# Final residual-and-layernorm block reworked: four buffer sets, smaller chunks, normalising step moved to the scalar engine

A Trainium2 kernel in raw Bass, reviewed for correctness before it was run.

## The reference

~~~python
import numpy as np
import jax
import jax.numpy as jnp
def _softmax(x, axis=-1):
    return jax.nn.softmax(x, axis=axis)
def _gelu(x):
    return jax.nn.gelu(x, approximate=True)
def _silu(x):
    return jax.nn.silu(x)
def _sigmoid(x):
    return jax.nn.sigmoid(x)
def _layernorm(x, axis=-1, eps=1e-05):
    m = jnp.mean(x, axis=axis, keepdims=True)
    v = jnp.var(x, axis=axis, keepdims=True)
    return (x - m) / jnp.sqrt(v + eps)
def _scatter_add(tgt, idx, src, axis=0):
    return tgt.at[idx].add(src)
def _segment_sum(src, seg, n):
    return jax.ops.segment_sum(src, seg, n)
kernel_name = 'mk_vit_tower_postln_d1_tok_img768_r4_0dd60a'
def setup_inputs(seed: int=0):
    np.random.seed(seed)
    _w = jnp.asarray
    def _rec_inputs():
        import jax
        import jax.numpy as jnp
        _rk = jax.random.key(seed)
        x = 127.472 + 73.6052 * jax.random.normal(jax.random.fold_in(_rk, 1), (64, 224, 224, 3), jnp.float32)
        return x
    x = _rec_inputs()
    def _L0_tok_setup():
        import jax, jax.numpy as jnp
        import numpy as np
        B, H, W_IMG, C = (128, 224, 224, 3)
        P = 16
        NP = H // P * (W_IMG // P)
        D = P * P * C
        PROJ = 192
        def _img2patch(images):
            b = images.shape[0]
            x = images.reshape(b, H // P, P, W_IMG // P, P, C)
            x = x.transpose(0, 1, 3, 2, 4, 5)
            return x.reshape(b, NP, D)
        key = jax.random.key(seed)
        k1, k2, k3, k4 = jax.random.split(key, 4)
        images = jax.random.uniform(k1, (B, H, W_IMG, C), dtype=jnp.float32) * 255.0
        W = jax.random.normal(k2, (D, PROJ), dtype=jnp.float32) * 0.02
        b = jnp.zeros((PROJ,), dtype=jnp.float32)
        class_token = jax.random.normal(k3, (PROJ,), dtype=jnp.float32) * 0.02
        pos_emb = jax.random.normal(k4, (NP + 1, PROJ), dtype=jnp.float32) * 0.02
        return {'images': images, 'W': W, 'b': b, 'class_token': class_token, 'pos_emb': pos_emb}
    _L0_tok_all = _L0_tok_setup()
    _L0_tok_in = {k: v for k, v in _L0_tok_all.items() if k in ('W', 'b', 'class_token', 'pos_emb')}
    del _L0_tok_all
    def _L0_attn_setup():
        import math
        import jax, jax.numpy as jnp
        import numpy as np
        B, T, C, NH = (2, 1024, 192, 12)
        HS = C // NH
        key = jax.random.key(seed)
        k1, k2, k3 = jax.random.split(key, 3)
        x = jax.random.normal(k1, (B, T, C), dtype=jnp.float32)
        w_attn = jax.random.normal(k2, (C, 3 * C), dtype=jnp.float32) * 0.02
        b_attn = jnp.zeros((3 * C,), dtype=jnp.float32)
        w_proj = jax.random.normal(k3, (C, C), dtype=jnp.float32) * 0.02
        b_proj = jnp.zeros((C,), dtype=jnp.float32)
        return {'x': x, 'w_attn': w_attn, 'b_attn': b_attn, 'w_proj': w_proj, 'b_proj': b_proj}
    _L0_attn_all = _L0_attn_setup()
    _L0_attn_in = {k: v for k, v in _L0_attn_all.items() if k in ('w_attn', 'b_attn', 'w_proj', 'b_proj')}
    del _L0_attn_all
    def _L0_ffn_setup():
        import jax, jax.numpy as jnp
        import numpy as np
        E = 8
        TOP_K = 2
        CAP_RATIO = 1.2
        key = jax.random.key(seed)
        k1, k2, k3, k4 = jax.random.split(key, 4)
        B, L, D, H = (2, 512, 192, 512)
        x = jax.random.normal(k1, (B, L, D), dtype=jnp.float32)
        Wg = jax.random.normal(k2, (D, E), dtype=jnp.float32) * 0.02
        W1 = jax.random.normal(k3, (E, D, 2 * H), dtype=jnp.float32) * 0.02
        W2 = jax.random.normal(k4, (E, H, D), dtype=jnp.float32) * 0.02
        return {'x': x, 'Wg': Wg, 'W1': W1, 'W2': W2}
    _L0_ffn_all = _L0_ffn_setup()
    _L0_ffn_in = {k: v for k, v in _L0_ffn_all.items() if k in ('Wg', 'W1', 'W2')}
    del _L0_ffn_all
    return {'x': x, 'L0_tok_W': _L0_tok_in['W'], 'L0_tok_b': _L0_tok_in['b'], 'L0_tok_class_token': _L0_tok_in['class_token'], 'L0_tok_pos_emb': _L0_tok_in['pos_emb'], 'L0_attn_w_attn': _L0_attn_in['w_attn'], 'L0_attn_b_attn': _L0_attn_in['b_attn'], 'L0_attn_w_proj': _L0_attn_in['w_proj'], 'L0_attn_b_proj': _L0_attn_in['b_proj'], 'L0_ffn_Wg': _L0_ffn_in['Wg'], 'L0_ffn_W1': _L0_ffn_in['W1'], 'L0_ffn_W2': _L0_ffn_in['W2']}
def reference(x, L0_tok_W, L0_tok_b, L0_tok_class_token, L0_tok_pos_emb, L0_attn_w_attn, L0_attn_b_attn, L0_attn_w_proj, L0_attn_b_proj, L0_ffn_Wg, L0_ffn_W1, L0_ffn_W2):
    import jax
    import jax.numpy as jnp
    def _L0_tok_ref(images, W, b, class_token, pos_emb):
        import jax, jax.numpy as jnp
        import numpy as np
        B, H, W_IMG, C = (128, 224, 224, 3)
        P = 16
        NP = H // P * (W_IMG // P)
        D = P * P * C
        PROJ = 192
        def _img2patch(images):
            b = images.shape[0]
            x = images.reshape(b, H // P, P, W_IMG // P, P, C)
            x = x.transpose(0, 1, 3, 2, 4, 5)
            return x.reshape(b, NP, D)
        x = images / 255.0
        patches = _img2patch(x)
        proj = jnp.einsum('bnd,de->bne', patches, W) + b
        cls = jnp.broadcast_to(class_token, (images.shape[0], 1, PROJ))
        emb = jnp.concatenate([cls, proj], axis=1) + pos_emb
        return emb
    def _L0_attn_ref(x, w_attn, b_attn, w_proj, b_proj):
        import math
        import jax, jax.numpy as jnp
        import numpy as np
        B, T, C, NH = (2, 1024, 192, 12)
        HS = C // NH
        Bx, Tx, Cx = x.shape
        qkv = x @ w_attn + b_attn
        q, k, v = jnp.split(qkv, 3, axis=-1)
        q = q.reshape(Bx, Tx, NH, HS).transpose(0, 2, 1, 3)
        k = k.reshape(Bx, Tx, NH, HS).transpose(0, 2, 1, 3)
        v = v.reshape(Bx, Tx, NH, HS).transpose(0, 2, 1, 3)
        att = jnp.einsum('bhqd,bhkd->bhqk', q, k) * (1.0 / math.sqrt(HS))
        causal = jnp.tril(jnp.ones((Tx, Tx), dtype=bool))
        att = jnp.where(causal[None, None, :, :], att, -jnp.inf)
        att = jax.nn.softmax(att, axis=-1)
        y = jnp.einsum('bhqk,bhkd->bhqd', att, v)
        y = y.transpose(0, 2, 1, 3).reshape(Bx, Tx, Cx)
        y = y @ w_proj + b_proj
        return y
    def _L0_ffn_ref(x, Wg, W1, W2):
        import jax, jax.numpy as jnp
        import numpy as np
        E = 8
        TOP_K = 2
        CAP_RATIO = 1.2
        B, L, D = x.shape
        H = W2.shape[1]
        xf = x.reshape(-1, D)
        N = xf.shape[0]
        capacity = int(CAP_RATIO * N / E)
        logits = xf @ Wg
        scores, idx = jax.lax.top_k(logits, TOP_K)
        weights = jax.nn.softmax(scores, axis=-1)
        xpad = jnp.concatenate([xf, jnp.zeros((1, D), xf.dtype)], axis=0)
        wpad_zero = jnp.zeros((1,), weights.dtype)
        out = jnp.zeros((N, D), x.dtype)
        for k in range(TOP_K):
            ik = idx[:, k]
            onehot = ik[:, None] == jnp.arange(E)[None, :]
            pos = jnp.cumsum(onehot, axis=0) - 1
            posk = jnp.take_along_axis(pos, ik[:, None], axis=1)[:, 0]
            keep = posk < capacity
            buf = jnp.full((E, capacity), N, dtype=jnp.int32)
            buf = buf.at[ik, posk].set(jnp.arange(N, dtype=jnp.int32), mode='drop')
            xg = xpad[buf]
            h = jnp.einsum('ecd,edh->ech', xg, W1)
            act = h[..., :H] * jax.nn.silu(h[..., H:])
            ye = jnp.einsum('ech,ehd->ecd', act, W2)
            wk = jnp.where(keep, weights[:, k], 0.0)
            w_buf = jnp.concatenate([wk, wpad_zero])[buf]
            out = out.at[buf.reshape(-1)].add((w_buf[..., None] * ye).reshape(E * capacity, D), mode='drop')
        return out.reshape(B, L, D)
    h = _L0_tok_ref(x, L0_tok_W, L0_tok_b, L0_tok_class_token, L0_tok_pos_emb)
    h = _layernorm(h + _L0_attn_ref(h, L0_attn_w_attn, L0_attn_b_attn, L0_attn_w_proj, L0_attn_b_proj), axis=-1)
    h = _layernorm(h + _L0_ffn_ref(h, L0_ffn_Wg, L0_ffn_W1, L0_ffn_W2), axis=-1)
    return h
_drawn_inputs = setup_inputs
def setup_inputs(seed=0):
    import zlib
    import numpy as np
    out = dict(_drawn_inputs(seed))
    spreads = {'L0_tok_b': (0.0, 0.1), 'L0_attn_b_attn': (0.0, 0.1), 'L0_attn_b_proj': (0.0, 0.1)}
    factors = {'L0_tok_class_token': 4.414, 'L0_ffn_Wg': 7.245, 'L0_ffn_W1': 8.0, 'L0_ffn_W2': 8.0}
    for name, (base, spread) in spreads.items():
        noise = np.random.default_rng([zlib.crc32(name.encode()), seed]).standard_normal(out[name].shape)
        drawn = base * np.exp(spread * noise) if base else spread * noise
        out[name] = jnp.asarray(drawn.astype(out[name].dtype))
    for name, factor in factors.items():
        out[name] = (out[name] * factor).astype(out[name].dtype)
    return out
~~~

## The kernel before

This version passed the check below.

Parts that the change does not touch are left out, as marked.

~~~python
from contextlib import ExitStack
import concourse.bass as bass
from concourse import mybir
F32 = mybir.dt.float32
F32R = mybir.dt.float32r
F16 = mybir.dt.float16
BF16 = mybir.dt.bfloat16
I32 = mybir.dt.int32
U32 = mybir.dt.uint32
ALU = mybir.AluOpType
ACT = mybir.ActivationFunctionType
AX = mybir.AxisListType
P = 128
B, T, C = 64, 197, 192
N = B * T
NH, HD = 12, 16
KT = 768 // P
C2 = C - P
NPAIR = B // 2
TI = T + 1
TP = 2 * TI
T1 = TI - P
STEPS = NH
NSTEP = NPAIR * STEPS
E, K2 = 8, 2
HID = 512
CAP = int(1.2 * N / E)
TILE3 = 3 * P
SEG = -(-CAP // TILE3) * TILE3
NSLOT = E * K2 * SEG
ROW = C + 2
FAR = 1.0e6
EPS = 1e-5
SCALE = HD ** -0.5
VW = HD + 1
HM = HID // P
WCOLS = 2 * 2 * HID + HM * C
NWORDS = 256
TRIES = 5
TILES = [(im, hf, im * TI + hf * P, T1 if hf else P) for im in range(2) for hf in range(2)]
REAL = [T - P if hf else P for _, hf, _, _ in TILES]
PIECES = [
# ... lines 43 to 50 left out
def stages_of(i):
    return tuple(k for k in (1, 2, 3, 4) if 0 <= i - (k - 1) < NPAIR)
def uses(bank, stages, before=None):
    names = [n for _, _, n, _ in PIECES]
    upto = names.index(before) if before else len(names)
    return sum(1 for _, st, _, b in PIECES[:upto] if b == bank and st in stages)
def uses_before(i, bank):
    if isinstance(i, int):
        return sum(uses(bank, stages_of(n)) for n in range(i))
    return i * uses(bank, (1, 3)) + (uses_before(2, bank) - 2 * uses(bank, (1, 3)))
def run_bodies(eng, body):
    for i in range(4):
        body(i, i // 2, i % 2, stages_of(i))
# ... lines 64 to 66 left out
    for i in range(NPAIR, NPAIR + 3):
        body(i, i // 2, i % 2, stages_of(i))
def wait(eng, sem, value):
    if not (isinstance(value, int) and value <= 0):
        eng.wait_ge(sem, value)
class Words:
    def __init__(self, eng, words):
        self.eng, self.words, self.n = eng, words, 0
    def wait(self, *waits):
        for sem, value in waits:
            wait(self.eng, sem, value)
        self.n += 1
        w = self.words
# ... lines 80 to 82 left out
class Banks:
# ... lines 84 to 88 left out
    def count(self, name):
        b = self.bank[name]
        return uses_before(self.i, b) + uses(b, self.stages, name)
    def wait_free(self, eng, name):
        wait(eng, self.drained[self.bank[name]], self.count(name))
    def wait_full(self, eng, name):
        wait(eng, self.full[self.bank[name]], self.count(name) + 1)
    def is_drained(self, name):
        return self.drained[self.bank[name]], self.count(name) + 1
    def wait_drained(self, eng, name):
        wait(eng, *self.is_drained(name))
class Chain:
    def __init__(self, eng, sem, base):
        self.eng, self.sem, self.base, self.n = eng, sem, base, 0
    def mark(self, ins):
        self.n += 1
        return ins.then_inc(self.sem, 1)
    def sync(self):
        wait(self.eng, *self.last())
    def last(self):
        return self.sem, self.base + self.n
def repeat(ap, n):
    s = list(ap.shape)
    return ap.unsqueeze(1).broadcast_to([s[0], n] + s[1:])
def attention_block(nc, d):
    with ExitStack() as ctx:
        def sb(name, shape, dt):
            return ctx.enter_context(nc.sbuf_tensor(name, shape, dt))
        def sem(name):
            return ctx.enter_context(nc.semaphore(name))
# ... lines 119 to 173 left out
        G = [ctx.enter_context(nc.psum_tensor(f"G{n}", [P, 512], F32)) for n in range(2)]
        PV = ctx.enter_context(nc.psum_tensor("PV", [P, 512], F32))
        MT = ctx.enter_context(nc.psum_tensor("MT", [P, 512], F32))
        S = ctx.enter_context(nc.psum_tensor("S", [P, 2, 512], F32))
        ST = ctx.enter_context(nc.psum_tensor("ST", [P, 2, 512], F32))
# ... lines 179 to 203 left out
        SETS = 18
        NCLEAR = E * K2 + 5
        READY = 6
# ... lines 207 to 213 left out
        @block.sync
        def _(sp):
            for dst, name in loads:
                sp.dma_start(dst[:], d[name]).then_inc(s_w, 16)
            def body(i, turn, par, stages):
                if 1 in stages:
                    if not isinstance(i, int) or i >= 2:
                        body_at(i - 2).wait_full(sp, "E1")
                    sp.dma_start(x[par][:], d["xt"][i]).then_inc(s_x[par], 16)
                if 3 in stages:
                    p = i - 2
                    sp.wait_ge(s_x1, p + 1)
                    for n, (im, hf, _, _) in enumerate(TILES):
                        sp.dma_start(d["x1"][bass.ds(p * (2 * T) + (im * T + hf * P), REAL[n]), :],
                                     pay[par][0:REAL[n], n, 2:2 + C]).then_inc(s_st1[par], 16)
            run_bodies(sp, body)
            for par in range(2):
                sp.wait_ge(s_st1[par], NPAIR // 2 * 4 * 16)
        @block.gpsimd
        def _(pool):
# ... lines 234 to 240 left out
            for n in range(2):
                pool.memset(vs[n][:, :, :, 0, HD:VW], 1.0).then_inc(s_const, 1)
                c = ROW - 1 if n == 0 else 1
                pool.memset(blank[:, n, :, c:c + 1], FAR).then_inc(s_blank, 1)
            def body(i, turn, par, stages):
                g = body_at(i)
                for s in range(STEPS):
                    n = (i - 1) * STEPS + s - 2
                    if (2 in stages or s < 2) and is_step(n):
                        b = s % 2
                        words.wait((s_exp, n + 1))
                        pool.affine_select(out=p32[b][:, :, 0:P], in_=p32[b][:, :, 0:P],
                                           compare_op=ALU.is_ge, fill=0.0, base=0,
# ... lines 254 to 260 left out
                    if s < 8 and 4 in stages:
                        p, o = i - 3, 1 - par
                        t, k = s // 2, s % 2
                        if s == 0:
                            words.wait((s_clear, 16 * NCLEAR), (s_slot, p + 1))
                        first = 2 if k == 0 else 0
                        pool.indirect_dma_start(
# ... lines 268 to 271 left out
                    if s == 7 and 3 in stages:
                        pool.wait_ge(s_var, i - 1)
                        pool.tensor_tensor(rstd[:], rstd[:], half[:], ALU.pow).then_inc(s_rstd, 1)
                    if s == 7 and 1 in stages:
                        g.wait_drained(pool, "E1")
# ... lines 277 to 280 left out
                if 1 in stages:
                    part, v3, r3 = v_parts(par)
                    pool.wait_ge(s_vhi, i * 2 + 1)
                    pool.tensor_tensor(r3, v3, part[0], ALU.subtract).then_inc(s_vstep, 1)
                    pool.wait_ge(s_vhi, i * 2 + 2)
                    pool.tensor_tensor(part[2], r3, part[1], ALU.subtract).then_inc(s_vsplit, 1)
            run_bodies(pool, body)
            for par in range(2):
                pool.wait_ge(s_sc[par], NPAIR // 2 * 8 * 16)
        @block.scalar
        def _(act):
            act.wait_ge(s_blank, 2)
            act.wait_ge(s_set, SETS)
            for e in range(E):
                for k in range(K2):
                    at = (e * K2 + k) * SEG
                    dst = d["lists"][at:at + SEG, :].rearrange("(p a t) c -> p a (t c)", p=P, t=TRIES)
                    src = blank[:, k].rearrange("p t c -> p (t c)")
                    act.dma_start(dst, repeat(src, SEG // P // TRIES)).then_inc(s_clear, 16)
            yd = d["y"].rearrange("(p t) c -> p (t c)", p=P)
            for q in range(4):
                dst = yd[:, q * 49 * C:(q + 1) * 49 * C].rearrange("p (a c) -> p a c", c=7 * C)
                act.dma_start(dst, repeat(zeros[:], 7)).then_inc(s_clear, 16)
            act.dma_start(yd[:, 196 * C:197 * C], zeros[:, 0:C]).then_inc(s_clear, 16)
            act.wait_ge(s_w, 16 * len(loads))
# ... lines 306 to 311 left out
            act.activation(wp_hi[:].rearrange("p a b -> p (a b)"), raw[:, a:], ACT.Copy)\
                .then_inc(s_whi, 1)
            def twice(dst, src):
                return act.activation(dst[:].rearrange("p t (a b) -> p t a b", a=2),
                                      src[:, :, P:C].unsqueeze(2).broadcast_to([P, 4, 2, C2]), ACT.Copy)
            def hi_pair(g, name, dst, sem_):
                g.wait_full(act, name)
                act.activation(dst, G[g.bank[name]][:, 0:TP], ACT.Copy).then_inc(sem_, 1)
            def body(i, turn, par, stages):
                g = body_at(i)
                for s in range(STEPS):
# ... lines 323 to 327 left out
                    if (2 in stages or s < 2) and is_step(n - 2):
                        b = s % 2
                        act.wait_ge(s_st, n - 1)
                        wait(act, s_plo, n - 3)
                        act.activation(p32[b][:, :, 0:TI], ST[:, :, 0:TI], ACT.Exp, scale=SCALE)
                        act.activation(p32[b][0:T1, :, TI:TI + T1], ST[0:T1, :, TI:TI + T1],
                                       ACT.Exp, scale=SCALE).then_inc(s_exp, 1)
                    if s == 2 and 1 in stages:
                        g.wait_drained(act, "E1")
                        twice(h_twice, h).then_inc(s_htwice, 1)
                    for name in g.pieces(s):
# ... lines 339 to 347 left out
                        elif name[:2] == "QK":
                            t = int(name[2:])
                            g.wait_full(act, name)
                            act.activation(qk_hi[t][:], src[:, 0:TP], ACT.Identity,
                                           bias=bqk[:, t:t + 1]).then_inc(s_hi1, 1)
                        elif name[:2] == "SL" and int(name[2:]) % 2 == 0:
                            g.wait_full(act, name)
# ... lines 355 to 372 left out
                    if (2 in stages or s < 2) and is_step(n - 2):
                        act.wait_ge(s_mask, n * 2 - 2)
                        wait(act, s_pv, n - 3)
                        act.activation(p_hi[s % 2][:], p32[s % 2][:], ACT.Copy).then_inc(s_phi, 1)
                if 1 in stages:
# ... lines 378 to 386 left out
        def _(pe):
            pe.wait_ge(s_w, 16 * len(loads))
            pe.wait_ge(s_const, READY)
            def turned(g, name, src, first, width=P):
                g.wait_free(pe, name)
                b = g.bank[name]
# ... lines 393 to 396 left out
            def five(out, lhs, rhs):
                for n in range(5):
                    mm = pe.matmul(out, lhs[n], rhs[n], start=(n == 0), stop=(n == 4))
                return mm
            def body(i, turn, par, stages):
                g = body_at(i)
                pb = 1 - par
                for s in range(STEPS):
# ... lines 405 to 407 left out
                    if 2 in stages:
                        if s == 0:
                            body_at(i - 1).wait_drained(pe, "SL10")
                            body_at(i - 1).wait_drained(pe, "SL11")
                        wait(pe, s_m, n)
                        for hh in range(2):
                            hp = slice(64 * hh, 64 * hh + 64)
# ... lines 415 to 422 left out
                    if (2 in stages or s < 1) and is_step(n - 1):
                        q = (s - 1) % 2
                        pe.wait_ge(s_m, n)
                        wait(pe, s_mrow, n - 1)
                        pe.transpose(MT[0:2, 0:P], rmax[q][:, 0, :], ident[:])
                        pe.transpose(MT[0:2, P:TI], rmax[q][0:T1, 1, :], ident[0:T1, 0:T1])\
                            .then_inc(s_mt, 1)
                    if (2 in stages or s < 2) and is_step(n - 2):
# ... lines 431 to 434 left out
                        pe.wait_ge(s_mrow, n - 1)
                        wait(pe, s_exp, n - 2)
                        for hh in range(2):
                            hp = slice(64 * hh, 64 * hh + 64)
# ... lines 439 to 443 left out
                            mm = pe.matmul(ST[0:T1, hh, TI:TI + T1], row2[:, hh, 0:T1],
                                           row[:, P:TI], start=False, stop=True)
                        mm.then_inc(s_st, 1)
                    for name in g.pieces(s):
                        b = g.bank[name]
                        if name[0] == "E":
                            if name == "E0":
                                pe.wait_ge(s_x[par], (turn + 1) * 16)
                            g.wait_free(pe, name)
                            for hf in range(2):
# ... lines 454 to 544 left out
                    if (2 in stages or s < 3) and is_step(n - 3):
# ... lines 546 to 548 left out
                        pe.wait_ge(s_plo, n - 2)
                        wait(pe, s_pvt, n - 3)
                        if s3 == 0:
                            pe.wait_ge(s_vsplit, i - (0 if s >= 3 else 1))
# ... lines 553 to 567 left out
        def _(dve):
            dve.wait_ge(s_w, 16 * len(loads))
            dve.tensor_tensor(addend[:], postab[:], biastab[:], ALU.add).then_inc(s_const, 1)
            dve.wait_ge(s_whi, 2)
            a = 2 * 3 * C
# ... lines 573 to 580 left out
            D3 = 23
            def rest(src, hi, lo, rows):
                return dve.tensor_tensor(lo[rows], src[rows, 0:TP], hi[rows].bitcast(F32), ALU.subtract)
            def body(i, turn, par, stages):
                g = body_at(i)
                every, upper = slice(0, P), slice(C2, P)
# ... lines 587 to 589 left out
                for s in range(STEPS):
                    n = (i - 1) * STEPS + s
                    if 2 in stages:
                        dve.wait_ge(s_s, n + 1)
                        wait(dve, s_mt, n - 1)
                        q = s % 2
                        dve.tensor_reduce(rmax[q][:, 0, :], S[:, :, 0:P], AX.X, ALU.max, negate=True)
                        dve.tensor_reduce(rmax[q][0:T1, 1, :], S[0:T1, :, P:P + TI], AX.X, ALU.max,
                                          negate=True).then_inc(s_m, 1)
                    for name in g.pieces(s):
                        b = g.bank[name]
                        src = G[b]
                        if name[0] == "E":
                            g.wait_full(dve, name)
                            if name == "E0":
                                wait(dve, s_hb, i)
                            for hf in range(2):
                                t = 2 * int(name[1]) + hf
# ... lines 608 to 613 left out
                        elif name in ("TX0", "TX1", "TY0", "TY1"):
# ... lines 615 to 618 left out
                            else:
                                dve.wait_ge(s_hi3, p * 2 + (k + 1))
                                hi, lo = (y0_hi, y0_lo) if k == 0 else (y1, y1)
                            rest(src, hi, lo, every if k == 0 else upper).then_inc(drained[b], 1)
                        elif name[:2] == "QK":
                            t = int(name[2])
# ... lines 625 to 635 left out
                        elif name[0] == "V":
                            g.wait_full(dve, name)
                            wait(dve, s_vsplit, i)
                            for hf in range(2):
                                t = 2 * int(name[1]) + hf
# ... lines 641 to 645 left out
                        elif name[:2] == "PR":
                            g.wait_full(dve, name)
                            wait(dve, s_hb, i - 1)
                            for hf in range(2):
                                t = 2 * int(name[2]) + hf
# ... lines 651 to 655 left out
                            if name == "PR1":
# ... lines 657 to 660 left out
                                ch.mark(ins)
                                words.wait(ch.last())
                                for t in range(4):
                                    ins = dve.bn_aggr(mv[:, t, :], stats[:, t, :])
                                ch.mark(ins)
                                ch.sync()
                                dve.tensor_scalar(rstd[:], mv[:, :, 1], EPS, None, ALU.add)\
                                    .then_inc(s_var, 1)
                        elif name == "LG":
                            g.wait_full(dve, name)
                            lv = src[:, 0:4 * E].rearrange("p (a b e) -> p a b e", b=2, e=E)
                            dst = logit[:].rearrange("p (a b) e -> p a b e", b=2)
                            dve.tensor_copy(dst[:, :, 0], lv[:, :, 0])
                            dve.tensor_copy(dst[0:T1, :, 1], lv[0:T1, :, 1]).then_inc(drained[b], 1)
                            words.wait(g.is_drained("LG"))
                            for t in range(4):
                                ins = dve.max(top[:, t, :], logit[:, t, :])
                            ch.mark(ins)
                            words.wait(ch.last())
                            for t in range(4):
                                ins = dve.max_index(topi[:, t, :], top[:, t, :], logit[:, t, :])
# ... lines 682 to 731 left out
                    if s == 7 and 3 in stages:
                        if not isinstance(i, int) or p >= 2:
                            dve.wait_ge(s_st1[par], (turn - 1) * 4 * 16)
                            dve.wait_ge(s_sc[par], (turn - 1) * 8 * 16)
                        dve.wait_ge(s_rstd, p + 1)
                        for t in range(4):
                            ins = dve.tensor_scalar(pb[:, t, 2:2 + C], r[:, t, :], mv[:, t, 0:1],
# ... lines 739 to 745 left out
                    if (2 in stages or s < 3) and is_step(n - 3):
# ... lines 747 to 749 left out
                        if j3 == 0:
                            wait(dve, s_y, (i - 1 if s >= 3 else i - 2) * 2 + im3)
                        for hf, rows in ((0, P), (1, T1)):
                            v = PV[0:rows, hf * P:hf * P + 6 * VW]\
# ... lines 754 to 769 left out
def expert_block(nc, d):
    CPE = K2 * SEG // TILE3
    NC2 = 2 * CPE
    W1C = 2 * 2 * HID
    with ExitStack() as ctx:
        def sb(name, shape, dt):
            return ctx.enter_context(nc.sbuf_tensor(name, shape, dt))
        def sem(name):
            return ctx.enter_context(nc.semaphore(name))
# ... lines 779 to 797 left out
        XT = [ctx.enter_context(nc.psum_tensor(f"XT{n}", [P, 512], F32)) for n in range(2)]
        UP = [ctx.enter_context(nc.psum_tensor(f"UP{n}", [P, 512], F32)) for n in range(2)]
        GT = [ctx.enter_context(nc.psum_tensor(f"GT{n}", [P, 512], F32)) for n in range(2)]
        Y = [ctx.enter_context(nc.psum_tensor(f"Y{n}", [P, 512], F32)) for n in range(2)]
# ... lines 802 to 826 left out
        @block.sync
        def _(sp):
            sp.dma_start(ident[:], d["ident"]).then_inc(s_id, 16)
            for e in range(2):
                sp.dma_start(raw[e][:], d["wexp"][e]).then_inc(s_raw[e], 16)
            chunk_rows = d["lists"].rearrange("(n p t) c -> n p t c", p=P, t=3)
            with sp.Fori(0, E // 2) as it:
                for cc in range(NC2):
                    if cc < 2:
                        sp.wait_ge(s_split, it * NC2 + cc if cc else it * NC2)
                    else:
                        sp.wait_ge(s_split, it * NC2 + (cc - 1))
                    sp.dma_start(rows[cc % 2][:], chunk_rows[it * NC2 + cc])\
                        .then_inc(s_rows[cc % 2], 16)
                    if cc % CPE == 2:
                        e = cc // CPE
                        sp.wait_ge(s_wlo, it * 20 + 10 * (e + 1))
                        sp.dma_start(raw[e][:], d["wexp"][it * 2 + (e + 2)]).then_inc(s_raw[e], 16)
        @block.gpsimd
        def _(pool):
# ... lines 847 to 853 left out
            def scatter(it, cc, t):
                n = 3 * cc + t
                words.wait((s_yout, it * (3 * NC2) + (n + 1)))
                q = 3 * (cc % 2) + t
                pool.indirect_dma_start(
# ... lines 859 to 861 left out
            def columns_twice(it, cc):
                q, (x0, _, _) = cc % 2, layout(cc)
                words.wait((s_rows[q], it * (NC2 // 2 * 16) + 16 * (cc // 2 + 1)),
                      (s_xt, it * NC2 + max(cc - 1, 0)))
                pool.tensor_copy(twice[q][:].rearrange("p t (a b) -> p t a b", a=2),
                                 rows[q][:, :, x0 + P:x0 + C].unsqueeze(2).broadcast_to([P, 3, 2, C2]))\
                    .then_inc(s_twice, 1)
            with pool.Fori(0, E // 2) as it:
                columns_twice(it, 0)
                for cc in range(NC2):
# ... lines 872 to 874 left out
                    if j == 0:
                        pool.wait_ge(s_raw[e], (it + (1 if e else 2)) * 16)
                    words.wait((s_ug, it * (4 * NC2) + 4 * cc))
                    src, hi, _ = parts(j, e)
                    pool.tensor_copy(hi, src).then_inc(s_whi, 1)
# ... lines 880 to 887 left out
        def _(pe):
            pe.wait_ge(s_id, 16)
            def turn_rows(it, cc):
# ... lines 891 to 897 left out
                mm.then_inc(s_xt, 1)
            def first(it, cc, m):
                n, q, e = 4 * cc + m, cc % 2, cc // CPE
                if m == 0:
# ... lines 902 to 948 left out
        def _(act):
# ... lines 950 to 953 left out
            def y_lo(it, cc, t):
                n = 3 * cc + t
                act.wait_ge(s_y, it * (3 * NC2) + (n + 1))
                act.activation(ylo[n % 2][:], Y[n % 2][:, C:2 * C], ACT.Copy,
                               scale=wt[cc % 4][:, t:t + 1]).then_inc(s_ylo, 1)
            def hidden_hi(it, cc, m):
                act.wait_ge(s_a, it * (4 * NC2) + (4 * cc + m + 1))
                act.activation(a_hi[cc % 2][:, m], a32[m % 2][:], ACT.Copy).then_inc(s_ahi, 1)
            with act.Fori(0, E // 2) as it:
                rows_hi(it, 0)
                for cc in range(NC2):
                    for m in range(HM):
                        act.wait_ge(s_ug, it * (4 * NC2) + (4 * cc + m + 1))
                        act.activation(gate[m % 2][:], GT[m % 2][:, 0:TILE3], ACT.Silu).then_inc(s_gate, 1)
                        if cc and m < 3:
                            y_lo(it, cc - 1, m)
                        if m:
                            hidden_hi(it, cc, m - 1)
                        if m == 1 and cc + 1 < NC2:
                            rows_hi(it, cc + 1)
                    hidden_hi(it, cc, HM - 1)
# ... lines 975 to 977 left out
        def _(dve):
            def split_piece(k, j, e):
                dve.wait_ge(s_whi, k)
                src, hi, lo = parts(j, e)
                dve.tensor_tensor(lo, src, hi.bitcast(F32), ALU.subtract).then_inc(s_wlo, 1)
            for j in range(10):
                split_piece(j + 1, j, 0)
            def rows_lo(it, cc):
                q, (x0, w, to) = cc % 2, layout(cc)
                dve.wait_ge(s_rows[q], it * (NC2 // 2 * 16) + 16 * (cc // 2 + 1))
                if cc >= 4:
                    for t in range(3):
                        dve.wait_ge(s_out[3 * q + t], it * (NC2 // 2 * 16) + 16 * (cc // 2 - 1))
                else:
                    for t in range(3):
                        dve.wait_ge(s_out[3 * q + t], it * (NC2 // 2 * 16))
                dve.tensor_copy(wt[cc % 4][:], rows[q][:, :, w])
                dve.tensor_copy(target[cc % 4][:], rows[q][:, :, to])
                dve.wait_ge(s_xhi, it * (2 * NC2) + (2 * cc + 2))
                dve.tensor_tensor(x0_lo[q][:], XT[0][:, 0:TILE3], x0_hi[q][:].bitcast(F32), ALU.subtract)
                dve.tensor_tensor(x1[q][C2:P, :], XT[1][C2:P, 0:TILE3], x1[q][C2:P, :].bitcast(F32),
                                  ALU.subtract).then_inc(s_split, 1)
            def y_out(it, cc, t):
                n, q = 3 * cc + t, 3 * (cc % 2) + t
                dve.wait_ge(s_ylo, it * (3 * NC2) + (n + 1))
                dve.wait_ge(s_out[q], it * (NC2 // 2 * 16) + 16 * (cc // 2)) if cc >= 2 else \
                    dve.wait_ge(s_out[q], it * (NC2 // 2 * 16))
                dve.scalar_tensor_tensor(out=yout[q][:], in0=Y[n % 2][:, 0:C], scalar=wt[cc % 4][:, t:t + 1],
                                         in1=ylo[n % 2][:], op0=ALU.mult, op1=ALU.add).then_inc(s_yout, 1)
            def hidden_lo(it, cc, m):
                dve.wait_ge(s_ahi, it * (4 * NC2) + (4 * cc + m + 1))
                dve.tensor_tensor(a_lo[cc % 2][:, m], a32[m % 2][:], a_hi[cc % 2][:, m].bitcast(F32),
                                  ALU.subtract).then_inc(s_alo, 1)
            with dve.Fori(0, E // 2) as it:
                rows_lo(it, 0)
                for cc in range(NC2):
                    for m in range(HM):
                        dve.wait_ge(s_alo, it * (4 * NC2) + max(4 * cc + m - 1, 0))
                        dve.wait_ge(s_gate, it * (4 * NC2) + (4 * cc + m + 1))
                        dve.tensor_tensor(a32[m % 2][:], UP[m % 2][:, 0:TILE3], gate[m % 2][:], ALU.mult)\
                            .then_inc(s_a, 1)
                        if cc and m < 3:
                            y_out(it, cc - 1, m)
                        if m:
                            hidden_lo(it, cc, m - 1)
                        if m == 1 and cc + 1 < NC2:
                            rows_lo(it, cc + 1)
                    split_piece(it * 20 + (10 + cc + 1), cc % CPE, 1 - cc // CPE)
                    hidden_lo(it, cc, HM - 1)
                for t in range(3):
                    y_out(it, NC2 - 1, t)
def last_block(nc, d, out):
    TPP = 7
    NCH = N // (P * TPP)
    REST = N - NCH * P * TPP
    with ExitStack() as ctx:
        def sb(name, shape, dt):
            return ctx.enter_context(nc.sbuf_tensor(name, shape, dt))
        def sem(name):
            return ctx.enter_context(nc.semaphore(name))
        a = [sb(f"t_x{n}", [P, TPP, C], F32) for n in range(2)]
        y0 = [sb(f"t_y0_{n}", [P, TPP, C], F32) for n in range(2)]
        y1 = [sb(f"t_y1_{n}", [P, TPP, C], F32) for n in range(2)]
        o = [sb(f"t_o{n}", [P, TPP, C], F32) for n in range(2)]
        stats = [sb(f"t_stats{n}", [P, TPP, 6], F32) for n in range(2)]
        mv = [sb(f"t_mv{n}", [P, TPP, 2], F32) for n in range(2)]
        rstd = [sb(f"t_rstd{n}", [P, TPP], F32) for n in range(2)]
        half = sb("t_half", [P, TPP], F32)
        word_v = sb("t_word", [1, NWORDS], F32)
        s_in = [sem("t_loaded0"), sem("t_loaded1")]
        s_half, s_sum, s_all = sem("t_half_ready"), sem("first_sum"), sem("sum_ready")
        s_stat, s_mv, s_var, s_rstd = sem("t_stats"), sem("t_mean"), sem("t_variance"), sem("t_rstd")
        s_o = sem("t_out_ready")
        s_st = [sem("t_stored0"), sem("t_stored1")]
        block = ctx.enter_context(nc.Block())
        def views(ap, first):
            return ap[first:first + NCH * P * TPP, :].rearrange("(n p t) c -> n p t c", p=P, t=TPP)
        x_v, y0_v, y1_v, out_v = (views(ap, f) for ap, f in
                                  ((d["x1"], 0), (d["y"], 0), (d["y"], N), (out, 0)))
        def chunks(eng, body):
            for c in range(2):
                body(c, c // 2, c % 2, P, TPP)
            with eng.Fori(1, NCH // 2) as it:
                for par in range(2):
                    body(it * 2 + par, it, par, P, TPP)
            body(NCH, NCH // 2, 0, REST, 1)
        @block.sync
        def _(sp):
            def body(c, turn, par, rows, t):
                wait(sp, s_o, c - 1)
                for dst, v, ap, f in ((a, x_v, d["x1"], 0), (y0, y0_v, d["y"], 0), (y1, y1_v, d["y"], N)):
                    src = v[c] if rows == P else ap[f + N - REST:f + N, :].unsqueeze(1)
                    sp.dma_start(dst[par][0:rows, 0:t, :], src).then_inc(s_in[par], 16)
            chunks(sp, body)
        @block.gpsimd
        def _(pool):
            pool.memset(half[:], -0.5).then_inc(s_half, 1)
            pool.memset(word_v[:], 0.0).then_inc(s_half, 1)
            pool.wait_ge(s_half, 2)
            def body(c, turn, par, rows, t):
                pool.wait_ge(s_in[par], (turn + 1) * 48)
                pool.tensor_tensor(a[par][0:rows, 0:t], a[par][0:rows, 0:t], y0[par][0:rows, 0:t],
                                   ALU.add).then_inc(s_sum, 1)
                if not isinstance(c, int) or c:
                    power(c - 1, 1 - par, P, TPP)
            def power(c, par, rows, t):
                pool.wait_ge(s_var, c + 1)
                pool.tensor_tensor(rstd[par][0:rows, 0:t], rstd[par][0:rows, 0:t], half[0:rows, 0:t],
                                   ALU.pow).then_inc(s_rstd, 1)
            chunks(pool, body)
            power(NCH, 0, REST, 1)
        @block.vector
        def _(dve):
            words = Words(dve, word_v)
            def finish(c, turn, par, rows, t):
                dve.wait_ge(s_rstd, c + 1)
                wait(dve, s_st[par], turn * 16)
                for n in range(t):
                    ins = dve.tensor_scalar(o[par][0:rows, n, :], a[par][0:rows, n, :],
                                            mv[par][0:rows, n, 0:1], rstd[par][0:rows, n:n + 1],
                                            ALU.subtract, ALU.mult)
                ins.then_inc(s_o, 1)
            def body(c, turn, par, rows, t):
                if isinstance(c, int) and c == 0:
                    dve.wait_ge(s_half, 2)
                dve.wait_ge(s_sum, c + 1)
                dve.tensor_tensor(a[par][0:rows, 0:t], a[par][0:rows, 0:t], y1[par][0:rows, 0:t],
                                  ALU.add).then_inc(s_all, 1)
                dve.wait_ge(s_all, c + 1)
                for n in range(t):
                    ins = dve.bn_stats(stats[par][0:rows, n, :], a[par][0:rows, n, :])
                ins.then_inc(s_stat, 1)
                words.wait((s_stat, c + 1))
                for n in range(t):
                    ins = dve.bn_aggr(mv[par][0:rows, n, :], stats[par][0:rows, n, :])
                ins.then_inc(s_mv, 1)
                dve.wait_ge(s_mv, c + 1)
                dve.tensor_scalar(rstd[par][0:rows, 0:t], mv[par][0:rows, 0:t, 1], EPS, None, ALU.add)\
                    .then_inc(s_var, 1)
                if not isinstance(c, int) or c:
                    finish(c - 1, turn if par else turn - 1, 1 - par, P, TPP)
            chunks(dve, body)
            finish(NCH, NCH // 2, 0, REST, 1)
        @block.scalar
        def _(act):
            def body(c, turn, par, rows, t):
                act.wait_ge(s_o, c + 1)
                dst = out_v[c] if rows == P else out[N - REST:N, :].unsqueeze(1)
                act.dma_start(dst, o[par][0:rows, 0:t, :]).then_inc(s_st[par], 16)
            chunks(act, body)
            act.wait_ge(s_st[0], (NCH // 2 + 1) * 16)
            act.wait_ge(s_st[1], NCH // 2 * 16)
def build(nc, d, out):
    d = dict(d)
    d["x1"] = nc.dram_tensor("x1_tokens", [N, C], F32).ap()
    d["lists"] = nc.dram_tensor("expert_lists", [NSLOT, ROW], F32).ap()
    d["y"] = nc.dram_tensor("expert_results", [K2 * N, C], F32).ap()
    attention_block(nc, d)
    expert_block(nc, d)
    last_block(nc, d, out)
def kernel(x, L0_tok_W, L0_tok_b, L0_tok_class_token, L0_tok_pos_emb, L0_attn_w_attn,
           L0_attn_b_attn, L0_attn_w_proj, L0_attn_b_proj, L0_ffn_Wg, L0_ffn_W1, L0_ffn_W2):
    import ml_dtypes
    import numpy as np
    import concourse.bacc as bacc
    from concourse.bass_utils import run_bass_kernel_spmd
    f32, bf16 = np.float32, ml_dtypes.bfloat16
    ins = {}
    px = np.asarray(x).reshape(B, 14, 16, 14, 16, 3).transpose(2, 4, 5, 0, 1, 3)
    px = px.reshape(KT, P, NPAIR, 2, T - 1)
    xt = np.zeros((NPAIR, P, KT, 2, TI), f32)
    xt[..., 1:T] = px.transpose(2, 1, 0, 3, 4)
    ins["xt"] = xt.reshape(NPAIR, P, KT, TP)
    ins["wtok"] = np.asarray(L0_tok_W).reshape(KT, P, C).transpose(1, 0, 2)
    def feature_tiles(w):
        return np.stack([w[:P], np.concatenate([w[P:], w[P:]])], axis=1)
    heads = np.arange(C).reshape(3, 64)
    order = np.concatenate([np.concatenate([g, C + g]) for g in heads] + [2 * C + np.arange(C)])
    wa, ba = np.asarray(L0_attn_w_attn)[:, order], np.asarray(L0_attn_b_attn)[order]
    wp, bp = np.asarray(L0_attn_w_proj), np.asarray(L0_attn_b_proj)
    ins["raw"] = np.concatenate([feature_tiles(wa).reshape(P, -1), feature_tiles(wp).reshape(P, -1)], axis=1)
    ins["bqk"] = ba[:2 * C].reshape(3, P).T
    ins["bv"] = np.broadcast_to(ba[2 * C:], (P, C))
    ins["bp"] = np.broadcast_to(bp, (P, C))
    def token_tiles(t):
        full = np.zeros((2 * P, C), f32)
        full[:T] = t
        return full.reshape(2, P, C).transpose(1, 0, 2)
    ins["pos"] = token_tiles(np.asarray(L0_tok_pos_emb))
    ins["bias"] = token_tiles(np.concatenate([np.asarray(L0_tok_class_token)[None],
                                              np.broadcast_to(np.asarray(L0_tok_b), (T - 1, C))]))
    wg = np.asarray(L0_ffn_Wg)
    ins["wg0"], ins["wg1"] = wg[:P], wg[P:]
    w1, w2 = np.asarray(L0_ffn_W1), np.asarray(L0_ffn_W2)
    wexp = np.stack([np.concatenate([
        feature_tiles(w1[e % E]).reshape(P, -1),
        w2[e % E].reshape(HM, P, C).transpose(1, 0, 2).reshape(P, -1)], axis=1) for e in range(E + 2)])
    ins["wexp"] = wexp
    sel = np.zeros((P, 2, 2, 2, P), bf16)
    for jj in range(2):
        for hh in range(2):
            for r in range(4):
                for e in range(HD):
                    src, dst = HD * (2 * jj + hh) + e, 64 * hh + HD * r + e
                    sel[src, 0, jj, r % 2, dst] = 1
                    sel[64 + src, 1, jj, r // 2, dst] = 1
    ins["sel"] = sel.reshape(P, 8 * P)
    row2 = np.zeros((2, 2, P), bf16)
# ... lines 1186 to 1188 left out
    ins["ident"] = np.eye(P, dtype=f32)
    ins["masks"] = np.stack([np.eye(P), np.where(n[None] > n[:, None], -1e30, 0.0), np.ones((P, P)),
                             n[:, None] < n[None]], axis=1).astype(bf16)
    ins["iota8"] = np.broadcast_to(np.arange(E, dtype=f32), (P, E))
# ... lines 1193 to 1197 left out
    for name, value in ins.items():
        arrays[f"in_{name}"] = np.ascontiguousarray(value)
        d[name] = nc.dram_tensor(f"in_{name}", value.shape, mybir.dt.from_np(value.dtype),
                                 kind="ExternalInput").ap()
    out = nc.dram_tensor("out", [N, C], F32, kind="ExternalOutput").ap()
# ... lines 1203 to 1206 left out
~~~

## The change

The last block adds the two expert results to the token rows and layer-normalises them. It now rotates four buffer sets instead of two, so loads, sums, statistics and stores of neighbouring chunks overlap further. The final `(a - mean) * rstd` moves from the vector engine to the scalar engine as one activation with per-token scale `rstd` and bias `-mean * rstd`. Chunks become six tokens per partition, and the 320 leftover rows are handled as 64 partitions by five tokens.

~~~diff
--- before.py
+++ after.py
@@ -1026,108 +1026,116 @@
                     hidden_lo(it, cc, HM - 1)
                 for t in range(3):
                     y_out(it, NC2 - 1, t)
 def last_block(nc, d, out):
-    TPP = 7
-    NCH = N // (P * TPP)
+    TPP = 6
+    NB = 4
+    NCH = N // (P * TPP) // NB * NB
     REST = N - NCH * P * TPP
+    RT = 5
+    RP = REST // RT
+    assert RP * RT == REST and RP <= P
     with ExitStack() as ctx:
         def sb(name, shape, dt):
             return ctx.enter_context(nc.sbuf_tensor(name, shape, dt))
         def sem(name):
             return ctx.enter_context(nc.semaphore(name))
-        a = [sb(f"t_x{n}", [P, TPP, C], F32) for n in range(2)]
-        y0 = [sb(f"t_y0_{n}", [P, TPP, C], F32) for n in range(2)]
-        y1 = [sb(f"t_y1_{n}", [P, TPP, C], F32) for n in range(2)]
-        o = [sb(f"t_o{n}", [P, TPP, C], F32) for n in range(2)]
-        stats = [sb(f"t_stats{n}", [P, TPP, 6], F32) for n in range(2)]
-        mv = [sb(f"t_mv{n}", [P, TPP, 2], F32) for n in range(2)]
-        rstd = [sb(f"t_rstd{n}", [P, TPP], F32) for n in range(2)]
+        a, y0, y1, o = ([sb(f"t_{name}_{n}", [P, TPP, C], F32) for n in range(NB)]
+                        for name in ("x", "y0", "y1", "o"))
+        stats = [sb(f"t_stats{n}", [P, TPP, 6], F32) for n in range(NB)]
+        mv = [sb(f"t_mv{n}", [P, TPP, 2], F32) for n in range(NB)]
+        var, rstd, shift = ([sb(f"t_{name}_{n}", [P, TPP], F32) for n in range(NB)]
+                            for name in ("var", "rstd", "shift"))
         half = sb("t_half", [P, TPP], F32)
         word_v = sb("t_word", [1, NWORDS], F32)
-        s_in = [sem("t_loaded0"), sem("t_loaded1")]
+        s_in = [sem(f"t_loaded{n}") for n in range(NB)]
         s_half, s_sum, s_all = sem("t_half_ready"), sem("first_sum"), sem("sum_ready")
         s_stat, s_mv, s_var, s_rstd = sem("t_stats"), sem("t_mean"), sem("t_variance"), sem("t_rstd")
-        s_o = sem("t_out_ready")
-        s_st = [sem("t_stored0"), sem("t_stored1")]
+        s_shift, s_o = sem("t_shift"), sem("t_out_ready")
+        s_st = [sem(f"t_stored{n}") for n in range(NB)]
         block = ctx.enter_context(nc.Block())
         def views(ap, first):
             return ap[first:first + NCH * P * TPP, :].rearrange("(n p t) c -> n p t c", p=P, t=TPP)
+        def rest(ap, first):
+            return ap[first + N - REST:first + N, :].rearrange("(p t) c -> p t c", t=RT)
         x_v, y0_v, y1_v, out_v = (views(ap, f) for ap, f in
                                   ((d["x1"], 0), (d["y"], 0), (d["y"], N), (out, 0)))
         def chunks(eng, body):
-            for c in range(2):
-                body(c, c // 2, c % 2, P, TPP)
-            with eng.Fori(1, NCH // 2) as it:
-                for par in range(2):
-                    body(it * 2 + par, it, par, P, TPP)
-            body(NCH, NCH // 2, 0, REST, 1)
+            for c in range(NB):
+                body(c, 0, c, P, TPP)
+            with eng.Fori(1, NCH // NB) as it:
+                for q in range(NB):
+                    body(it * NB + q, it, q, P, TPP)
+            body(NCH, NCH // NB, 0, RP, RT)
         @block.sync
         def _(sp):
-            def body(c, turn, par, rows, t):
-                wait(sp, s_o, c - 1)
+            def body(c, turn, q, rows, t):
+                wait(sp, s_o, c - (NB - 1))
                 for dst, v, ap, f in ((a, x_v, d["x1"], 0), (y0, y0_v, d["y"], 0), (y1, y1_v, d["y"], N)):
-                    src = v[c] if rows == P else ap[f + N - REST:f + N, :].unsqueeze(1)
-                    sp.dma_start(dst[par][0:rows, 0:t, :], src).then_inc(s_in[par], 16)
+                    src = v[c] if rows == P else rest(ap, f)
+                    sp.dma_start(dst[q][0:rows, 0:t, :], src).then_inc(s_in[q], 16)
             chunks(sp, body)
         @block.gpsimd
         def _(pool):
             pool.memset(half[:], -0.5).then_inc(s_half, 1)
             pool.memset(word_v[:], 0.0).then_inc(s_half, 1)
             pool.wait_ge(s_half, 2)
-            def body(c, turn, par, rows, t):
-                pool.wait_ge(s_in[par], (turn + 1) * 48)
-                pool.tensor_tensor(a[par][0:rows, 0:t], a[par][0:rows, 0:t], y0[par][0:rows, 0:t],
+            def power(c, q, rows, t):
+                pool.wait_ge(s_var, c + 1)
+                wait(pool, s_o, c - (NB - 1))
+                pool.tensor_tensor(rstd[q][0:rows, 0:t], var[q][0:rows, 0:t], half[0:rows, 0:t],
+                                   ALU.pow).then_inc(s_rstd, 1)
+            def body(c, turn, q, rows, t):
+                pool.wait_ge(s_in[q], (turn + 1) * 48)
+                pool.tensor_tensor(a[q][0:rows, 0:t], a[q][0:rows, 0:t], y0[q][0:rows, 0:t],
                                    ALU.add).then_inc(s_sum, 1)
                 if not isinstance(c, int) or c:
-                    power(c - 1, 1 - par, P, TPP)
-            def power(c, par, rows, t):
-                pool.wait_ge(s_var, c + 1)
-                pool.tensor_tensor(rstd[par][0:rows, 0:t], rstd[par][0:rows, 0:t], half[0:rows, 0:t],
-                                   ALU.pow).then_inc(s_rstd, 1)
+                    power(c - 1, (q - 1) % NB, P, TPP)
             chunks(pool, body)
-            power(NCH, 0, REST, 1)
+            power(NCH, 0, RP, RT)
         @block.vector
         def _(dve):
             words = Words(dve, word_v)
-            def finish(c, turn, par, rows, t):
+            dve.wait_ge(s_half, 2)
+            def turned_mean(c, q, rows, t):
                 dve.wait_ge(s_rstd, c + 1)
-                wait(dve, s_st[par], turn * 16)
-                for n in range(t):
-                    ins = dve.tensor_scalar(o[par][0:rows, n, :], a[par][0:rows, n, :],
-                                            mv[par][0:rows, n, 0:1], rstd[par][0:rows, n:n + 1],
-                                            ALU.subtract, ALU.mult)
-                ins.then_inc(s_o, 1)
-            def body(c, turn, par, rows, t):
-                if isinstance(c, int) and c == 0:
-                    dve.wait_ge(s_half, 2)
+                dve.scalar_tensor_tensor(out=shift[q][0:rows, 0:t], in0=mv[q][0:rows, 0:t, 0], scalar=-1.0,
+                                         in1=rstd[q][0:rows, 0:t], op0=ALU.mult, op1=ALU.mult)\
+                    .then_inc(s_shift, 1)
+            def body(c, turn, q, rows, t):
                 dve.wait_ge(s_sum, c + 1)
-                dve.tensor_tensor(a[par][0:rows, 0:t], a[par][0:rows, 0:t], y1[par][0:rows, 0:t],
+                dve.tensor_tensor(a[q][0:rows, 0:t], a[q][0:rows, 0:t], y1[q][0:rows, 0:t],
                                   ALU.add).then_inc(s_all, 1)
                 dve.wait_ge(s_all, c + 1)
                 for n in range(t):
-                    ins = dve.bn_stats(stats[par][0:rows, n, :], a[par][0:rows, n, :])
+                    ins = dve.bn_stats(stats[q][0:rows, n, :], a[q][0:rows, n, :])
                 ins.then_inc(s_stat, 1)
-                words.wait((s_stat, c + 1))
+                if not isinstance(c, int) or c:
+                    turned_mean(c - 1, (q - 1) % NB, P, TPP)
+                words.wait((s_stat, c + 1), (s_o, c - (NB - 1)))
                 for n in range(t):
-                    ins = dve.bn_aggr(mv[par][0:rows, n, :], stats[par][0:rows, n, :])
+                    ins = dve.bn_aggr(mv[q][0:rows, n, :], stats[q][0:rows, n, :])
                 ins.then_inc(s_mv, 1)
                 dve.wait_ge(s_mv, c + 1)
-                dve.tensor_scalar(rstd[par][0:rows, 0:t], mv[par][0:rows, 0:t, 1], EPS, None, ALU.add)\
+                dve.tensor_scalar(var[q][0:rows, 0:t], mv[q][0:rows, 0:t, 1], EPS, None, ALU.add)\
                     .then_inc(s_var, 1)
-                if not isinstance(c, int) or c:
-                    finish(c - 1, turn if par else turn - 1, 1 - par, P, TPP)
             chunks(dve, body)
-            finish(NCH, NCH // 2, 0, REST, 1)
+            turned_mean(NCH, 0, RP, RT)
         @block.scalar
         def _(act):
-            def body(c, turn, par, rows, t):
+            def body(c, turn, q, rows, t):
+                wait(act, s_st[q], turn * 16)
+                act.wait_ge(s_shift, c + 1)
+                for n in range(t):
+                    ins = act.activation(o[q][0:rows, n, :], a[q][0:rows, n, :], ACT.Identity,
+                                         bias=shift[q][0:rows, n:n + 1], scale=rstd[q][0:rows, n:n + 1])
+                ins.then_inc(s_o, 1)
                 act.wait_ge(s_o, c + 1)
-                dst = out_v[c] if rows == P else out[N - REST:N, :].unsqueeze(1)
-                act.dma_start(dst, o[par][0:rows, 0:t, :]).then_inc(s_st[par], 16)
+                dst = out_v[c] if rows == P else rest(out, 0)
+                act.dma_start(dst, o[q][0:rows, 0:t, :]).then_inc(s_st[q], 16)
             chunks(act, body)
-            act.wait_ge(s_st[0], (NCH // 2 + 1) * 16)
-            act.wait_ge(s_st[1], NCH // 2 * 16)
+            for q in range(NB):
+                act.wait_ge(s_st[q], (NCH // NB + (q == 0)) * 16)
 def build(nc, d, out):
     d = dict(d)
     d["x1"] = nc.dram_tensor("x1_tokens", [N, C], F32).ap()
     d["lists"] = nc.dram_tensor("expert_lists", [NSLOT, ROW], F32).ap()
~~~

## The check

The check is the build for the chip, then a run in the instruction-level simulator with its race detector on. The run must end, and the outputs must be finite and agree with the reference within bounds. The ways it can end:

A. it passes
B. a data race: two accesses to the same memory (SBUF, PSUM or DRAM) that nothing orders, a PSUM bank conflict among them
C. a semaphore race: a wait that different increments can meet, or an increment or clear that is not ordered with a wait and can change what the wait sees
D. deadlock or hang: instructions wait on each other for ever, whether the build finds the cycle, the simulator stops, or the run times out
E. NaN or inf turns up in an output or on the way
F. wrong values: finite, but they differ from the reference by more than the check allows
G. a read of memory that was never written or still holds another tile's data, or an access out of bounds
H. the build refuses the kernel: no space, an operand or instruction that the hardware rules do not allow, or a check of the builder such as low-precision accumulation
I. the chip stops the program with an error

## The review, before the run

**Chunk arithmetic.** N = 12608 and P*TPP = 768, so NCH = 16 and REST = 320 = 64 * 5, which satisfies the assert. Static chunks are 0 to 3. `Fori(1, 4)` gives chunks 4 to 15, and chunk 16 uses set 0 at turn 4. `views` covers rows 0 to 12287 and `rest` covers 12288 to 12607. For `y` with `first=N`, the tail ends at row 2N. Store regions are disjoint, and source and destination shapes agree ([64,5,192]).

**Loads into a, y0, y1.** `wait(sp, s_o, c - (NB - 1))` makes chunk c wait until chunks up to c-4 are normalised. Chunk 4 waits for 1, and chunk 16 waits for 13, so chunk 12 is done. The scalar engine is the last reader of `a`. Pool's read of `y0` and the vector read of `y1` precede that through `s_sum`, `s_shift` and `s_o`. Each `s_in[q]` receives three increments of 16 per turn, and Pool waits for `(turn + 1) * 48`. No later load on that semaphore is issued before this one is consumed.

**stats, mv, var.**
- `bn_aggr` waits for `s_stat >= c+1` and `s_o >= c-3`, so both old readers of `mv[q]` are finished.
- The following `tensor_scalar` waits for `s_mv`.
- `var[q]` is rewritten four chunks later. By then `turned_mean` has waited for the `s_rstd` that Pool's read of it raised.
- `turned_mean(c-1)` sits between `bn_stats` and `bn_aggr` but touches only the other set.

**rstd and shift.** Pool's `power` waits for `s_var >= c+1` and `s_o >= c-3` before overwriting `rstd[q]`, so chunk c-4's activations have read it. The vector engine writes `shift[q]` after `s_rstd`, which inherits that wait. Its own `bn_aggr` step also waited for it. The scalar engine waits only on `s_shift`. That increment follows the vector engine's wait on `s_rstd`, and its earlier waits on `s_all` and `s_stat`, so `a`, `rstd` and `shift` are all ordered.

**o and the stores.** `wait(act, s_st[q], turn * 16)` protects `o[q]`. At turn 4, set 0 needs 64, which the stores of chunks 0, 4, 8 and 12 supply. The store waits for `s_o >= c+1` from the last of the in-order activations. Final waits are 80 for set 0 (five stores) and 64 for the others (four).

**Progress.** In body c, Pool sums c and then computes power c-1, which needs `s_var >= c` from vector body c-1. The vector engine computes statistics of c, then `turned_mean(c-1)`. It then needs chunk c-4 output, whose shift was made in body c-3. Loading c needs output c-4, which needs only loads up to c-3. Neither dependency closes a cycle. The tails `power(NCH, 0, RP, RT)` and `turned_mean(NCH, 0, RP, RT)` complete chunk 16. In the first loop trip, `power(3)` waits for `s_o >= 4 - 1 - 3 = 0`, which is harmless; no wait is negative.

**Operand rules.** The Trainium skill's "ScalarE: Activation LUTs" page allows scale and bias as per-partition pointer operands. The kernel already uses Identity with a bias pointer and Copy with a scale pointer. `scalar_tensor_tensor` takes a float immediate here and two [rows, t] operands, one of them strided. All operands start at partition 0 and are fp32.

**Numerics.** `a*rstd + (-mean*rstd)` equals the old form up to fp32 rounding. The Identity function does not add an approximation that matters.

**Space.** Sixteen tensors of 4608 bytes come to 73,728 bytes per partition, plus small ones. There are 17 semaphores. Names are distinct, and `Words` is called nine times in the trace against 256 words.

**Least trust.** The larger footprint reuses more of the expert block's SBUF. The expert block's final unused weight prefetch into `raw[1]` must have landed by then, and part of that block's end is in omitted lines. The earlier version had the same block boundary and already reused some memory across it, so this is a small residual risk. Using both activation pointers at once is the other new combination.

Chances: A 91%, B 3%, C 1%, D 1%, E 0.5%, F 1%, G 0.5%, H 1.5%, I 0.5%.

Forecast: A

## The result

The version passed the check.

## Which parts matter

Each of these was run through the same check:

- the change without its part at lines 1077 to 1088 (from `def body(c, turn, par, rows, t):`) of the kernel before: was refused by the build ("IndexError: slice (Some(0), Some(320), None) for dimension 0 is out of range [0, 128] for [128, 6] /   line 1144, in build: last_block(nc, d, out) /   line 1077, in last_block: @block.gpsimd")
- the change without its part at lines 1092 to 1129 (from `def finish(c, turn, par, rows, t):`) of the kernel before: was refused by the build ("IndexError: slice (Some(0), Some(320), None) for dimension 0 is out of range [0, 128] for [128, 6, 192] /   line 1143, in build: last_block(nc, d, out) /   line 1095, in last_block: @block.vector")

## Why

The version passed: it built, the run ended, the race detector reported nothing, and the values agreed within bounds. The orderings below are read from the code, and the run agrees with them. It does not single out any one of them.

**Reloading a set.** `wait(sp, s_o, c - (NB - 1))` lets chunk c load only when chunks up to c-4 are normalised, and chunk c-4 is the previous user of set q. The scalar engine reads `a[q]` last and then raises `s_o`. The Pool read of `y0` and the vector read of `y1` lie before that, through `s_sum` and `s_shift`. With `c - NB` the load could overwrite `a[q]` while the activations still read it (not run).

**The small tensors.** The same load wait reaches them through `s_in`, `s_sum` and `s_var`. A vector or Pool step on chunk c therefore already follows the normalising of chunk c-4. The explicit `s_o` waits in `power` and in `words.wait((s_stat, c + 1), (s_o, c - (NB - 1)))` repeat that order. Whether the check needs them was not run.

**Reading `rstd` on the scalar engine.** For its inputs the scalar engine waits only for `s_shift`. The order comes from `turned_mean`, which has `dve.wait_ge(s_rstd, c + 1)` before it writes `shift` and raises `s_shift`. Without that wait, both the vector and the scalar engine could read `rstd` before Pool writes it (not run).

**The output buffer.** `wait(act, s_st[q], turn * 16)` holds the activations until the earlier stores from `o[q]` have landed. Set 0 reaches turn 4 and needs 64, which chunks 0, 4, 8 and 12 supply. With `(turn + 1) * 16` the scalar engine would stop at this wait. The store that raises the semaphore comes later in the same body, so it would never be issued (not run).

**Progress.** In vector body c, `turned_mean(c - 1, ...)` comes after the wait for `s_sum` of chunk c. So chunk c-1 is normalised only after chunk c is loaded. Four sets leave room for that lag. A load wait on `s_o` with the value `c` would make load c wait for chunk c-1, while chunk c-1 waits for load c (not run).

**The tail.** The old split left 64 rows, one per partition. Now NCH = 16 and REST = 320, more than 128 partitions, so the old split of one token per partition no longer fits, and every engine here uses `RP, RT` = 64, 5. Both runs with a part left out stopped at the old split, one in the Pool block and one in the vector block. With the old Pool part, or the old vector and scalar part, the build refused the slice of 320 on `[128, 6]` or `[128, 6, 192]`. That fits the old closing calls `power(NCH, 0, REST, 1)` and `finish(NCH, NCH // 2, 0, REST, 1)`.

**Numerics.** `shift` is `-mean * rstd`, and the activation computes `rstd * a + shift`. The Trainium skill's "ScalarE: Activation LUTs" page says scale and bias are applied as one fused multiply-add with a single rounding. The form is algebraically the old one, and the comparison passed. The size of any difference is not shown.

**Not settled.** Both partial runs stopped in the build, so neither tested a semaphore wait. The omitted end of the expert block cannot be read here, though the whole version passed with its memory layout.

## On a chip

No chip run is shown, so speed and the chip's exact activation results remain open. The Trainium skill's "ScalarE: Activation LUTs" page gives Identity a 1-ULP budget but also says that a function missing from the active table set writes wrong values without a fault. It adds that a compiler pass normally prevents this by placing the table loads.

## The review in hindsight

The forecast of A was right. The deciding work was the count of the four-chunk lag against `wait(sp, s_o, c - (NB - 1))`, together with the path from `s_rstd` through the vector engine to `s_shift`. The tail arithmetic, 320 = 64 * 5, is the point on which the partial runs bear, and the review checked it first.

Two points were left unsaid. The review rightly names the `s_o` waits in `power` and before `bn_aggr` as ordering `rstd` and `mv`. It does not say that the load wait already implies them through `s_in`, `s_sum` and `s_var`, so the root of that ordering is one line. The progress paragraph also leaves out the scalar engine's wait on `s_st`. The counts elsewhere in the review close it, because the needed stores are issued by earlier bodies of the same engine.

The doubt about the boundary with the expert block rested on lines left out. The run closed it for the simulator only.

## What to carry to other kernels

When buffer sets are added, find each wait that gates the reuse of a set, here the load wait on `s_o` and, for the output buffer, the wait on `s_st[q]`. Follow their order through every tensor of the set, and count the lag of the latest consumer against the number of sets. When the chunk size changes, recompute the remainder and check that every engine's tail call uses the new split. Here a remainder of 320 in one engine's old tail was enough for the build to refuse the kernel.
